# A change to a kernel

A Trainium2 kernel in raw Bass. Each change is traced through the code before it is run; then its result is given, and at the end why.

## The inputs

From the reference program:

~~~python
kernel_name = 'mk_adj_preln_d2_adj_r2_13adc2'
~~~

The reference program's inputs, by name, type and shape:

~~~text
x: float32 [2048, 512]
adj: float32 [2048, 2048]
L0_gnn_W_seq: float32 [512, 512]
L0_gnn_a1: float32 [32]
L0_gnn_a2: float32 [32]
L0_gnn_W_out: float32 [512, 512]
L0_gnn_b_out: float32 [512]
L1_gnn_adj_scaling_factor: float32 []
L1_gnn_weight: float32 [512, 512]
L1_gnn_wgt_alpha: float32 []
L1_gnn_act_alpha: float32 []
L1_gnn_act_alpha2: float32 []
~~~

## The kernel

This version passes the check below. Parts that the changes do not touch are left out, as marked.

~~~python
from contextlib import ExitStack
from types import SimpleNamespace
import concourse.bass as bass
from concourse import mybir
F32 = mybir.dt.float32
F16 = mybir.dt.float16
FP8 = mybir.dt.float8e4
U8 = mybir.dt.uint8
U32 = mybir.dt.uint32
ALU = mybir.AluOpType
ACT = mybir.ActivationFunctionType
AX_X = mybir.AxisListType.X
AX_XY = mybir.AxisListType.XY
RMAX = bass.bass_isa.ReduceOp.max
RADD = bass.bass_isa.ReduceOp.add
P = 128
SLOPE = 0.2
EPS = 1e-5
ACT_LEVELS = 15.0
WGT_LEVELS = 7.0
MAGIC = 1.5 * 2.0 ** 23
SHARP = 2.0 ** 100
ONE8 = 0x38
MONE8 = 0xB8
TWO8 = 0x40
H_SCALE = 2.0 ** 8
W_TOP = 2.0 ** 4
V_TOP = 2.0 ** 15
DEN_TOP = 2.0 ** 8
def gat_block_kernel(nc, x, adj, w_seq, a1, a2, w_out, b_out, adj_sf, w_l1, wgt_alpha, act_alpha, act_alpha2, out):
    N, D = x.shape
    DH = a1.shape[0]
    H = D // DH
    NT = N // P
    KC = D // P
    HP = 2
    NPAIR = H // HP
    NHALF = 2
    HN = N // NHALF
    HT = HN // P
    C = DH + 1
    HC = 2 * 2 * C
    WA = D + 2 * H
    JG = 4
    UG = NT // JG
    NG = HP * UG
    RING = NHALF * UG
    BODY = 2 * NHALF
    NU = NPAIR * NHALF
    HB = 4
    XG = 2
    XT = slice(XG * JG, XG * JG + JG)
    ACT_OF = [[2, 2, 3, 4, 0, 0, 4, 4], [3, 3, 3, 4, 0, 0, 4, 3]]
    ACT_PAIR = sum(sum(of) for of in ACT_OF)
    DVE_PAIR = NHALF * NG * JG - ACT_PAIR
    assert all(len(of) == NG and sum(of[HP * XG:HP * XG + HP]) == 0 for of in ACT_OF) and HT == 8 and N % (4 * P) == 0
    with ExitStack() as ctx:
        def sb(name, shape, dt):
            return ctx.enter_context(nc.sbuf_tensor(name, shape, dt))
        adjT = sb("adjT", [P, NT, N], U8)
        seqh = sb("seqh", [P, NT, H, DH], F32)
        region = sb("region", [P, 16384], F32)
        vparts = sb("vparts", [P, 2, NT, HP * HC], F16)
        s1row = sb("s1row", [P, NHALF, HP, HN], F32)
        wout16 = sb("wout16", [P, KC, 2, D], F16)
        wq = sb("wq", [P, KC, D], F16)
        vtmp = sb("vtmp", [P, 2, NT, HP, C], F32)
        sums = sb("sums", [P, 2, HT, HP, 2, C], F32)
        comb = sb("comb", [P, HT, HP, C], F32)
        rden = sb("rden", [P, HT, HP], F32)
        identf = sb("identf", [P, P], F32)
        identh = sb("identh", [P, P], F16)
        brow = sb("brow", [P, D], F32)
        s12 = sb("s12", [P, NT, 2 * H], F32)
        expab = sb("expab", [P, 2, NT, H], F32)
        denab = sb("denab", [P, 2, NT, H], F32)
        uvals = sb("uvals", [P, NT, H, 2], F32)
        tmpn = sb("tmpn", [P, NT, H], F32)
        tmps = sb("tmps", [P, NT, H], F32)
        negs2 = sb("negs2", [P, 2, HP, NT], F32)
        sharp2 = sb("sharp2", [P, 2, HP, NT], F32)
        early2 = sb("early2", [P, 2, HP, JG], F32)
        s1T = sb("s1T", [P, NT // 4, P], F32)
        maxes = sb("maxes", [P, H], F32)
        gmaxes = sb("gmaxes", [P, H], F32)
        deg = sb("deg", [P, NT], F32)
        empty = sb("empty", [P, NT], F32)
        fscale = sb("fscale", [P, NT], F32)
        par = sb("par", [P, 40], F32)
        lnst = sb("lnst", [P, 2, 6], F32)
        lnmv = sb("lnmv", [P, 2, 2], F32)
        lnve = sb("lnve", [P, 2], F32)
        lnrs = sb("lnrs", [P, 2], F32)
        lnrq = sb("lnrq", [P, 2], F32)
        lnnm = sb("lnnm", [P, 2], F32)
        def carver(start):
            at = [start]
            def carve(n):
                at[0] += n
                assert at[0] <= 16384
                return region[:, at[0] - n:at[0]]
            return carve
        masks8 = region[:].bitcast(U8).rearrange("p (s h t n) -> p s h t n", s=RING, h=HP, t=JG)
        masks = region[:].bitcast(FP8).rearrange("p (s h t n) -> p s h t n", s=RING, h=HP, t=JG)
        masksw = region[:].bitcast(U32).rearrange("p (s h t n) -> p s h t n", s=RING, h=HP, t=JG)
        adjTw = adjT[:].rearrange("p t n -> p (t n)").bitcast(U32).rearrange("p (t n) -> p t n", t=NT)
        adjT8 = adjT[:].rearrange("p t n -> p (t n)").bitcast(FP8).rearrange("p (t n) -> p t n", t=NT)
        diffw = wout16[:].rearrange("p c l n -> p (c l n)").bitcast(U32).rearrange("p (h t n) -> p h t n", h=HP, t=JG)
        diff = wout16[:].rearrange("p c l n -> p (c l n)").bitcast(FP8).rearrange("p (h t n) -> p h t n", h=HP, t=JG)
        carve = carver(16384 // RING)
        adjf = carve(2 * N).rearrange("p (b n) -> p b n", b=2)
        adjb = carve(N).bitcast(F16).rearrange("p (b n) -> p b n", b=2)
        xs = carve(2 * D).rearrange("p (b n) -> p b n", b=2)
        hf = carve(2 * D).rearrange("p (b n) -> p b n", b=2)
        h16 = carve(2 * D).bitcast(F16).rearrange("p (b l n) -> p b l n", b=2, l=2)
        wseq = carve(KC * WA).rearrange("p (c n) -> p c n", c=KC)
        wseq16 = carve(KC * WA).bitcast(F16).rearrange("p (c l n) -> p c l n", c=KC, l=2)
        hT = vtmp[:].rearrange("p a t h c -> p (a t h c)")[:, 0:HB * D].bitcast(F16).rearrange(
            "p (b l c n) -> p b l c n", b=HB, l=2, c=KC)
        vflat = vparts[:].rearrange("p a b c -> p (a b c)")
        prods = [v.rearrange("p (c h d) -> p c h d", c=KC, h=H) for v in (
            vflat[:, 0:2 * KC * D].bitcast(F32), sums[:].rearrange("p a t h k c -> p (a t h k c)")[:, 0:KC * D])]
        s1flat = s1row[:].rearrange("p a b c -> p (a b c)")
        wout = s1flat[:, 0:KC * D].rearrange("p (c n) -> p c n", c=KC)
        w1raw = s1flat[:, HP * HN:HP * HN + KC * D]
        wqflat = wq[:].rearrange("p c n -> p (c n)")
        tvals = comb[:].rearrange("p t h c -> p (t h c)")[:, 2 * DH:2 * DH + NT * H].rearrange("p (t h) -> p t h", t=NT)
        arow = comb[:].rearrange("p t h c -> p (t h c)")[:, 0:2 * DH].rearrange("p (a d) -> p a d", a=2)
        carve = carver(0)
        x1 = carve(NT * D).rearrange("p (t n) -> p t n", t=NT)
        supq = carve(NT * D // 2).bitcast(F16).rearrange("p (t n) -> p t n", t=NT)
        hidT = carve(2 * D).bitcast(F16).rearrange("p (b l c n) -> p b l c n", b=2, l=2, c=KC)
        zs = carve(2 * D).rearrange("p (b n) -> p b n", b=2)
        es = carve(2 * D).rearrange("p (b n) -> p b n", b=2)
        h2 = carve(2 * D).rearrange("p (b n) -> p b n", b=2)
        hid16 = vflat[:, 0:4 * D].rearrange("p (b l n) -> p b l n", b=2, l=2)
        qb = vflat[:, 4 * D:6 * D].rearrange("p (b n) -> p b n", b=2)
        qT = vflat[:, 6 * D:8 * D].rearrange("p (b c n) -> p b c n", b=2, c=KC)
        us = vflat[:, 9 * D:13 * D].bitcast(F32).rearrange("p (b n) -> p b n", b=2)
        outs = s1flat[:, 0:4 * D].rearrange("p (b n) -> p b n", b=4)
        bank = [ctx.enter_context(nc.psum_tensor(f"bank{i}", [P, 512], F32)) for i in range(8)]
        bank16 = [b[:].bitcast(F16).rearrange("p (t n) -> p t n", t=8) for b in bank]
        def pc(name):
            i = PAR.index(name)
            return par[:, i:i + 1]
        PAR = """adj_sf wgt_alpha act_alpha act_alpha2 minus_half minus_one minus_magic one w1_sum w1_total w1_nmean
            w1_ss w1_sstot w1_var w1_rstd w1_scale r_wa r_aa r_aa2 quant_scale deltas sup_scale r_sf sf_sf out_scale
            ws_part ws_max ws_c ws_r ws_back wo_part wo_max wo_c wo_r wo_scale v_bound v_r half_magic warm z_back""".split()
        names = """wseq_in arow_in par_in w1_in wout_in brow_in const_zero const_ready
            ws_part_ready ws_max_ready ws_chain wseq_scaled wseq_high wseq_split prod0 prod1 wa_summed wa_high wa_ready
            bn_done stats_ready ve_done rstd_done rq_done nm_ready h_ready hlow_ready hTp_ready hT_ready
            seqp_ready seq_done scorep_ready score_done adj_cast empty_done adj_fixed adjp_lo adjp_hi adjT_lo adjT_hi
            w1_sum_ready w1_total_ready w1_nmean_ready w1_ss_ready w1_sstot_ready w1_scale_ready w1_chain wq_ready
            params_ready param_chain s1Tp_ready s1T_copied s1_stored
            wo_part_ready wo_max_ready wo_high wo_ready zback_ready
            maxes_ready gmax_ready negs2_ready early_s2 prep_chain prep_dve prep_exp vals_ready u_ready
            s2_staged value_chain staged region_left mask_free act_masks masks_made masks_ready diff_ready
            bank_full evac_done comb_mul comb_add rden_done r_free gate
            x1_loaded hid_high hid_low hidp_ready hidT_ready zsum_ready z_ready e_ready r_ready x1_ready cbn_done
            cstats_ready cve crs crq cnm h2_ready qb_ready qTp_ready qT_ready supp_ready us_ready us_up sup_ready
            fin_full fin_done""".split()
        s = SimpleNamespace(**{n: ctx.enter_context(nc.semaphore(n)) for n in names})
        x_in = [ctx.enter_context(nc.semaphore(f"x_in{b}")) for b in range(2)]
        adj_in = [ctx.enter_context(nc.semaphore(f"adj_in{b}")) for b in range(2)]
        s1row_in = [ctx.enter_context(nc.semaphore(f"s1row_in{f}")) for f in range(NHALF)]
        out_done = [ctx.enter_context(nc.semaphore(f"out_done{b}")) for b in range(4)]
        s1_dram = nc.dram_tensor("s1_rows", (H, N), F32, kind="Internal").ap()
        def settled(eng):
            eng.sem_inc(s.gate)
        block = ctx.enter_context(nc.Block())
        A_STEPS = NT + 3
        SCORE_STEPS = [u + (4 if u < NT // 2 else 3 if u < NT - 2 else 2) for u in range(NT)]
        S1T_STEPS = [SCORE_STEPS[4 * c + 3] + 1 for c in range(NT // 4)]
        def score_tiles(step):
            return [u for u in range(NT) if SCORE_STEPS[u] == step]
        C_STEPS = NT + 8
        EARLY = {NT + 1: [(0, 8)], NT + 2: [(1, 9)], NT + 3: [(0, 10), (2, 8)], NT + 4: [(1, 11), (3, 8)],
                 NT + 5: [(2, 12), (0, 12)], NT + 6: [(3, 13), (1, 13)], NT + 7: [(0, 14), (2, 14)]}
        @block.sync
        def _(sp):
            sp.dma_start(xs[:, 0, :], x[0:P, :]).then_inc(x_in[0], 16)
            sp.dma_start(xs[:, 1, :], x[P:2 * P, :]).then_inc(x_in[1], 16)
            sp.dma_start(wseq[:, :, 0:D], w_seq.rearrange("(c p) n -> p c n", p=P)).then_inc(s.wseq_in, 16)
            for t in range(NT):
                if t >= 2:
                    sp.wait_ge(s.h_ready, t - 1)
                    sp.dma_start(xs[:, t % 2, :], x[t * P:(t + 1) * P, :]).then_inc(x_in[t % 2], 16)
                    sp.wait_ge(s.adj_cast, t - 1)
                sp.dma_start(adjf[:, t % 2, :], adj[t * P:(t + 1) * P, :]).then_inc(adj_in[t % 2], 16)
                if t == 1:
                    for a, v in enumerate((a1, a2)):
                        sp.dma_start(arow[:, a, :], v.rearrange("(a n) -> a n", a=1).broadcast_to((P, DH))).then_inc(s.arow_in, 16)
                    for n, v in (("adj_sf", adj_sf), ("wgt_alpha", wgt_alpha), ("act_alpha", act_alpha),
                                 ("act_alpha2", act_alpha2)):
                        sp.dma_start(pc(n), v.broadcast_to((P, 1))).then_inc(s.par_in, 16)
            def store_s1(c):
                sp.wait_ge(s.s1T_copied, c + 1)
                for g in range(4):
                    t = 4 * c + g
                    sp.dma_start(s1_dram[:, t * P:(t + 1) * P], s1T[2 * H * g:2 * H * g + H, c, :]).then_inc(s.s1_stored, 16)
            def row_load(f, pair):
                src = s1_dram[bass.ds(pair * HP, HP), f * HN:(f + 1) * HN]
                sp.dma_start(s1row[:, f, :, :], src.partition_broadcast(P)).then_inc(s1row_in[f], 16)
            for f in range(NHALF):
                for c in (2 * f, 2 * f + 1):
                    store_s1(c)
                sp.wait_ge(s.s1_stored, 16 * 8 * (f + 1))
                row_load(f, 0)
            with sp.Fori(1, NPAIR) as pair:
                for f in range(NHALF):
                    sp.wait_ge(s.masks_ready, pair * (2 * NG) + (f - 1) * NG)
                    row_load(f, pair)
            sp.dma_start(brow[:], b_out.rearrange("(a n) -> a n", a=1).broadcast_to((P, D))).then_inc(s.brow_in, 16)
            sp.wait_ge(s.masks_ready, (NU - 1) * NG)
            sp.dma_start(wout, w_out.rearrange("(c p) n -> p c n", p=P)).then_inc(s.wout_in, 16)
            sp.wait_ge(s.mask_free, RING + (NU - 1) * UG)
            for c in range(4):
                sp.dma_start(x1[:, 4 * c:4 * c + 4, :],
                             x.rearrange("(t p) n -> p t n", p=P)[:, 4 * c:4 * c + 4, :]).then_inc(s.x1_loaded, 16)
            sp.wait_ge(s.masks_ready, NU * NG)
            sp.dma_start(w1raw.rearrange("p (c n) -> p c n", c=KC),
                         w_l1.rearrange("(c p) n -> p c n", p=P)).then_inc(s.w1_in, 16)
            for t in range(NT):
                sp.wait_ge(s.fin_done, t + 1)
                sp.dma_start(out[t * P:(t + 1) * P, :], outs[:, t % 4, :]).then_inc(out_done[t % 4], 16)
            for b in range(4):
                sp.wait_ge(out_done[b], 16 * NT // 4)
        @block.gpsimd
        def _(pool):
            pool.memset(identf[:], 0.0).then_inc(s.const_zero, 1)
            pool.memset(identh[:], 0.0).then_inc(s.const_zero, 1)
            for n, v in (("minus_half", -0.5), ("minus_one", -1.0), ("minus_magic", -MAGIC), ("half_magic", MAGIC / 2), ("one", 1.0)):
                pool.memset(pc(n), v).then_inc(s.const_ready, 1)
# ... lines 234 to 251 left out
            def value_products():
                pool.wait_ge(s.wseq_scaled, 1)
                pool.wait_ge(s.arow_in, 32)
                wv = wseq[:, :, 0:D].rearrange("p c (h d) -> p c h d", h=H)
                for c in range(KC):
                    ins = pool.tensor_tensor(prods[1][:, c], wv[:, c], arow[:, 1:2, :].to_broadcast([P, H, DH]), ALU.mult)
                ins.then_inc(s.prod1, 1)
            links = [0]
            def link(ins):
                links[0] += 1
                ins.then_inc(s.param_chain, 1)
                pool.wait_ge(s.param_chain, links[0])
            def weight_scale():
                link(pool.tensor_scalar(pc("w1_var"), pc("w1_sstot"), 1.0 / (D * D - 1), None, ALU.mult))
                link(pool.tensor_tensor(pc("w1_rstd"), pc("w1_var"), pc("minus_half"), ALU.pow))
                link(pool.tensor_tensor(pc("r_wa"), pc("wgt_alpha"), pc("minus_one"), ALU.pow))
                pool.tensor_scalar(pc("w1_scale"), pc("w1_rstd"), pc("r_wa"), WGT_LEVELS, ALU.mult, ALU.mult
                                   ).then_inc(s.w1_scale_ready, 1)
            def layer2_scalars():
                pool.wait_ge(s.par_in, 64)
                link(pool.tensor_tensor(pc("r_aa"), pc("act_alpha"), pc("minus_one"), ALU.pow))
                link(pool.tensor_scalar(pc("quant_scale"), pc("r_aa"), ACT_LEVELS, None, ALU.mult))
                link(pool.tensor_tensor(pc("r_aa2"), pc("act_alpha2"), pc("minus_one"), ALU.pow))
                link(pool.tensor_scalar(pc("deltas"), pc("act_alpha"), pc("wgt_alpha"), 1.0 / WGT_LEVELS, ALU.mult, ALU.mult))
                link(pool.tensor_tensor(pc("sup_scale"), pc("deltas"), pc("r_aa2"), ALU.mult))
                link(pool.tensor_tensor(pc("r_sf"), pc("adj_sf"), pc("minus_one"), ALU.pow))
                link(pool.tensor_scalar(pc("sf_sf"), pc("r_sf"), pc("adj_sf"), -1.0 / ACT_LEVELS, ALU.mult, ALU.mult))
                pool.tensor_tensor(pc("out_scale"), pc("sf_sf"), pc("act_alpha2"), ALU.mult).then_inc(s.params_ready, 1)
# ... lines 280 to 298 left out
            VC = 3
            def stage_s2(pair, buf):
                heads = bass.ds(pair * HP, HP)
                pool.tensor_copy(negs2[:, buf].rearrange("p h t -> p t h"), tmpn[:, :, heads]).then_inc(s.s2_staged, 1)
                pool.tensor_copy(sharp2[:, buf].rearrange("p h t -> p t h"), tmps[:, :, heads]).then_inc(s.s2_staged, 1)
            def difference(unit, f):
                pool.wait_ge(s.masks_ready, unit * NG + HP * (XG + 1))
                if not isinstance(unit, int) or unit > 0:
                    pool.wait_ge(s.mask_free, unit * UG + (RING - UG + XG + 1))
                    settled(pool)
                for h in range(HP):
                    ins = pool.tensor_tensor(diffw[:, h], masksw[:, f * UG + XG, h],
                                             adjTw[:, XG * JG:(XG + 1) * JG, f * HN // 4:(f + 1) * HN // 4],
                                             ALU.add)
                ins.then_inc(s.diff_ready, 1)
# ... lines 314 to 377 left out
            def hidden_low(t):
                pool.wait_ge(s.hid_high, t + 1)
                if t >= 2:
                    pool.wait_ge(s.hidp_ready, t - 1)
                pool.tensor_tensor(hid16[:, t % 2, 1], seqh[:, t].rearrange("p h d -> p (h d)"), hid16[:, t % 2, 0],
                                   ALU.subtract).then_inc(s.hid_low, 1)
# ... lines 384 to 407 left out
        def _(act):
            for t in range(A_STEPS):
# ... lines 410 to 429 left out
                if t == NT:
                    act.wait_ge(s1row_in[0], 16)
                    act.wait_ge(s.early_s2, 1)
                    for h in range(HP):
                        for jt in range(ACT_OF[0][h]):
                            act.activation(masks[:, 0, h, jt, :], s1row[:, 0, h, :], ACT.Sigmoid, bias=early2[:, 1, h, jt:jt + 1],
                                           scale=SHARP, saturate=False).then_inc(s.act_masks, 1)
# ... lines 437 to 445 left out
            def act_unit(unit, s1_count, s2_count, w, f, first=0):
                act.wait_ge(s1row_in[f], s1_count)
                act.wait_ge(s.s2_staged, s2_count)
                for g in range(first, UG):
                    if g == XG:
                        continue
                    act.wait_ge(s.mask_free, unit * UG + (g + 1))
                    settled(act)
                    for h in range(HP):
                        for jt in range(ACT_OF[f][g * HP + h]):
                            act.activation(masks[:, f * UG + g, h, jt, :], s1row[:, f, h, :], ACT.Sigmoid,
                                           bias=sharp2[:, w, h, g * JG + jt:g * JG + jt + 1], scale=SHARP,
# ... lines 458 to 465 left out
            def hidden_high(t):
                act.wait_ge(s.r_free, NU if t < HT else NU + 1)
                if t >= 2:
                    act.wait_ge(s.hidp_ready, t - 1)
                    act.wait_ge(s.hid_low, t - 1)
                act.activation(hid16[:, t % 2, 0], seqh[:, t].rearrange("p h d -> p (h d)"), ACT.Copy).then_inc(s.hid_high, 1)
            act.wait_ge(s.zback_ready, 1)
            act.wait_ge(s.mask_free, RING + (NU - 1) * UG + XG + 1)
            act.activation(wout16[:, :, 0, :], wout, ACT.Copy, scale=pc("wo_scale")).then_inc(s.wo_high, 1)
            act.wait_ge(s.w1_in, 16)
# ... lines 476 to 484 left out
            for t in range(C_STEPS):
# ... lines 486 to 507 left out
                if 0 <= u < NT:
                    act.wait_ge(s.us_up, u + 1)
                    if u // JG == XG:
                        act.activation(supq[:, u, :], us[:, u % 2, :], ACT.Identity, bias=pc("half_magic"),
                                       scale=-0.5).then_inc(s.sup_ready, 1)
# ... lines 513 to 522 left out
        def _(dve):
            links = [0]
            def link(ins):
                links[0] += 1
                ins.then_inc(s.ws_chain, 1)
                dve.wait_ge(s.ws_chain, links[0])
            def scale_weights():
                dve.wait_ge(s.wseq_in, 16)
                dve.tensor_reduce(pc("ws_part"), wseq[:, :, 0:D], AX_XY, ALU.max, apply_absolute_value=True
                                  ).then_inc(s.ws_part_ready, 1)
                dve.wait_ge(s.ws_max_ready, 1)
                link(dve.tensor_scalar(pc("ws_c"), pc("ws_max"), 1e-30, None, ALU.max))
                link(dve.reciprocal(pc("ws_r"), pc("ws_c")))
                dve.tensor_scalar(pc("ws_back"), pc("ws_c"), 1.0 / (W_TOP * H_SCALE), None, ALU.mult)
                dve.tensor_scalar(wseq[:, :, 0:D], wseq[:, :, 0:D], pc("ws_r"), W_TOP, ALU.mult, ALU.mult
                                  ).then_inc(s.wseq_scaled, 1)
            def weights_low():
                dve.wait_ge(s.wseq_high, 1)
                dve.tensor_tensor(wseq16[:, :, 1, 0:D], wseq[:, :, 0:D], wseq16[:, :, 0, 0:D], ALU.subtract
                                  ).then_inc(s.wseq_split, 1)
            def times_a1():
                dve.wait_ge(s.arow_in, 32)
                dve.wait_ge(s.wseq_scaled, 1)
                wv = wseq[:, :, 0:D].rearrange("p c (h d) -> p c h d", h=H)
                for c in range(KC):
                    ins = dve.tensor_tensor(prods[0][:, c], wv[:, c], arow[:, 0:1, :].to_broadcast([P, H, DH]), ALU.mult)
                ins.then_inc(s.prod0, 1)
            def score_columns(a):
                dve.wait_ge((s.prod0, s.prod1)[a], 1)
                for c in range(KC):
                    ins = dve.tensor_reduce(wseq[:, c, D + a * H:D + (a + 1) * H], prods[a][:, c], AX_X, ALU.add)
                ins.then_inc(s.wa_summed, 1)
            def split_score_columns():
                dve.wait_ge(s.wa_summed, 2)
                dve.tensor_copy(wseq16[:, :, 0, D:WA], wseq[:, :, D:WA]).then_inc(s.wa_high, 1)
                dve.wait_ge(s.wa_high, 1)
                dve.tensor_tensor(wseq16[:, :, 1, D:WA], wseq[:, :, D:WA], wseq16[:, :, 0, D:WA], ALU.subtract
                                  ).then_inc(s.wa_ready, 1)
            def quantise_weights():
                dve.wait_ge(s.w1_scale_ready, 1)
                dve.tensor_scalar(w1raw, w1raw, pc("w1_nmean"), pc("w1_scale"), ALU.add, ALU.mult).then_inc(s.w1_chain, 1)
                dve.wait_ge(s.w1_chain, 1)
                dve.tensor_scalar(w1raw, w1raw, -WGT_LEVELS, WGT_LEVELS, ALU.max, ALU.min).then_inc(s.w1_chain, 1)
                dve.wait_ge(s.w1_chain, 2)
                dve.tensor_scalar(wqflat, w1raw, MAGIC, -MAGIC, ALU.add, ALU.add).then_inc(s.wq_ready, 1)
            def statistics(t):
                b = t % 2
                dve.wait_ge(x_in[b], 16 * (t // 2 + 1))
                dve.bn_stats(lnst[:, b, :], xs[:, b, :]).then_inc(s.bn_done, 1)
                dve.wait_ge(s.bn_done, t + 1)
                if t >= 2:
                    dve.wait_ge(s.nm_ready, t - 1)
                dve.bn_aggr(lnmv[:, b, :], lnst[:, b, :]).then_inc(s.stats_ready, 1)
            def own_masks(unit, w, f, g, h, early=False):
                for jt in range(ACT_OF[f][g * HP + h], JG):
                    dve.tensor_scalar(masks8[:, f * UG + g, h, jt, :], s1row[:, f, h, :],
                                      early2[:, 0, h, jt:jt + 1] if early else negs2[:, w, h, g * JG + jt:g * JG + jt + 1],
                                      float(TWO8 if g == XG else ONE8), ALU.is_ge, ALU.mult).then_inc(s.masks_made, 1)
            for t in range(A_STEPS):
                b = t % 2
                if t == 0:
                    statistics(0)
                if t + 1 < NT:
                    statistics(t + 1)
                if t == 0:
                    scale_weights()
                if t == 1:
                    times_a1()
                    weights_low()
                u = t - 3
                if 0 <= u < NT:
                    dve.wait_ge(s.seqp_ready, u + 1)
                    dve.tensor_scalar(seqh[:, u].rearrange("p h d -> p (h d)"), bank[2 + u % 2][:], pc("ws_back"), None,
                                      ALU.mult).then_inc(s.seq_done, 1)
                for u in score_tiles(t - 1):
                    dve.wait_ge(s.scorep_ready, u + 1)
                    dve.tensor_scalar(s12[:, u, :], bank[4 + 3 * (u % 2)][:, 0:2 * H], pc("ws_back"), None,
                                      ALU.mult).then_inc(s.score_done, 1)
                if t == NT - 2:
                    s2e = s12[:, 0:JG, H:H + HP].rearrange("p t h -> p h t")
                    dve.tensor_scalar(early2[:, 0], s2e, -1.0, None, ALU.mult)
                    dve.tensor_scalar(early2[:, 1], s2e, SHARP, None, ALU.mult).then_inc(s.early_s2, 1)
                if t < NT:
                    dve.wait_ge(s.adj_cast, t + 1)
                    dve.tensor_scalar(empty[:, t:t + 1], deg[:, t:t + 1], 0.5, None, ALU.is_lt).then_inc(s.empty_done, 1)
                    dve.wait_ge(s.empty_done, t + 1)
                    dve.tensor_scalar(adjb[:, b, :], adjb[:, b, :], empty[:, t:t + 1], None, ALU.add).then_inc(s.adj_fixed, 1)
                u = t - 1
                if 0 <= u < NT:
                    dve.wait_ge(s.hTp_ready, u + 1)
                    if u >= HB:
                        dve.wait_ge(s.scorep_ready, u - HB + 1)
                    dve.tensor_copy(hT[:, u % HB].rearrange("p l c n -> p (l c) n"), bank16[u % 2]).then_inc(s.hT_ready, 1)
                    dve.wait_ge(s.adjp_hi, u + 1)
                    columns = slice(u * P, (u + 1) * P)
                    dve.tensor_scalar(adjT[:, XT, columns], bank16[6][:, 0:JG], float(TWO8), None, ALU.mult)
                    dve.tensor_scalar(adjT[:, 12:16, columns], bank16[6][:, JG:8], float(MONE8), None, ALU.mult
                                      ).then_inc(s.adjT_hi, 1)
                if t == NT + 1:
                    dve.wait_ge(s1row_in[0], 16)
                    for h in range(HP):
                        own_masks(0, 0, 0, 0, h, early=True)
                if t == 2:
                    score_columns(0)
                if t == 3:
                    score_columns(1)
                    split_score_columns()
            dve.sem_inc(s.evac_done, HT)
            s1 = s12[:, :, 0:H]
            s2 = s12[:, :, H:2 * H]
            dve.wait_ge(s.score_done, NT)
            dve.tensor_reduce(maxes[:], s2.rearrange("p t h -> p h t"), AX_X, ALU.max).then_inc(s.maxes_ready, 1)
            dve.tensor_scalar(tmpn[:], s2, -1.0, None, ALU.mult).then_inc(s.negs2_ready, 1)
            dve.tensor_scalar(tmps[:], s2, SHARP, None, ALU.mult).then_inc(s.negs2_ready, 1)
            dve.tensor_scalar(pc("v_bound"), pc("ws_c"), float(D), 1.0, ALU.mult, ALU.max).then_inc(s.prep_chain, 1)
            dve.wait_ge(s.gmax_ready, 1)
            s2max = gmaxes[:].unsqueeze(1).to_broadcast([P, NT, H])
            dve.tensor_tensor(expab[:, 0], s2, s2max, ALU.subtract).then_inc(s.prep_chain, 1)
            dve.tensor_tensor(tvals, s1, s2max, ALU.add).then_inc(s.prep_chain, 1)
            dve.wait_ge(s.prep_chain, 3)
            dve.tensor_scalar(expab[:, 1], expab[:, 0], SLOPE, None, ALU.mult).then_inc(s.prep_dve, 1)
            dve.tensor_scalar(uvals[:, :, :, 0], tvals, 0.0, 1.0 - SLOPE, ALU.min, ALU.mult)
            dve.tensor_scalar(uvals[:, :, :, 1], tvals, 0.0, SLOPE - 1.0, ALU.max, ALU.mult).then_inc(s.prep_dve, 1)
            dve.reciprocal(pc("v_r"), pc("v_bound")).then_inc(s.prep_chain, 1)
            dve.wait_ge(s.prep_exp, 1)
            dve.wait_ge(s.prep_chain, 4)
            dve.tensor_scalar(denab[:], expab[:], DEN_TOP, None, ALU.mult).then_inc(s.vals_ready, 1)
            dve.wait_ge(s.vals_ready, 1)
            dve.tensor_scalar(expab[:], expab[:], pc("v_r"), V_TOP, ALU.mult, ALU.mult).then_inc(s.prep_chain, 1)
            dve.wait_ge(s.prep_chain, 5)
            for ab in (expab, denab):
                dve.tensor_scalar(ab[:, 0, XT], ab[:, 0, XT], 0.5, None, ALU.mult)
                ins = dve.tensor_scalar(ab[:, 1, XT], ab[:, 1, XT], -0.5, None, ALU.mult)
            ins.then_inc(s.vals_ready, 1)
            def split_wout():
                dve.wait_ge(s.wout_in, 16)
                dve.tensor_reduce(pc("wo_part"), wout, AX_XY, ALU.max, apply_absolute_value=True).then_inc(s.wo_part_ready, 1)
                dve.wait_ge(s.wo_max_ready, 1)
                link(dve.tensor_scalar(pc("wo_c"), pc("wo_max"), 1e-30, None, ALU.max))
                link(dve.reciprocal(pc("wo_r"), pc("wo_c")))
                dve.tensor_scalar(pc("z_back"), pc("wo_c"), pc("v_bound"), DEN_TOP / (V_TOP * W_TOP), ALU.mult, ALU.mult)
                dve.tensor_scalar(pc("wo_scale"), pc("wo_r"), W_TOP, None, ALU.mult).then_inc(s.zback_ready, 1)
            def split_wout_low():
                dve.wait_ge(s.wo_high, 1)
                dve.scalar_tensor_tensor(wout16[:, :, 1, :], wout, pc("wo_scale"), wout16[:, :, 0, :], ALU.mult, ALU.subtract
                                         ).then_inc(s.wo_ready, 1)
            def layer2_scales():
                dve.wait_ge(s.params_ready, 1)
                link(dve.tensor_scalar(fscale[:], empty[:], -1.0, 1.0, ALU.mult, ALU.add))
                dve.tensor_scalar(fscale[:], fscale[:], pc("out_scale"), None, ALU.mult)
                dve.wait_ge(s.brow_in, 16)
                dve.tensor_scalar(brow[:], brow[:], -1.0, None, ALU.add)
            def adjacency(pair, f, g, h):
                n = g * HP + h
                acts = f * sum(ACT_OF[0]) + sum(ACT_OF[f][:n + 1])
                dve.wait_ge(s.masks_made, pair * DVE_PAIR + (f * NG + n + 1) * JG - acts)
                dve.wait_ge(s.act_masks, pair * ACT_PAIR + acts)
                dve.tensor_tensor(masksw[:, f * UG + g, h], masksw[:, f * UG + g, h],
                                  adjTw[:, g * JG:(g + 1) * JG, f * HN // 4:(f + 1) * HN // 4],
                                  ALU.bitwise_and).then_inc(s.masks_ready, 1)
            def evacuate(unit, f, it):
                if it < HT - 1:
                    dve.wait_ge(s.bank_full, unit * (HT - 1) + (it + 1))
                else:
                    dve.wait_ge(s.mask_free, unit * UG + (UG + RING))
                dve.tensor_reduce(sums[:, f, it].rearrange("p h a c -> p (h a) c"),
                                  bank[it][:, 0:HP * HC].rearrange("p (k l c) -> p k c l", k=HP * 2, l=2),
                                  AX_X, ALU.add).then_inc(s.evac_done, 1)
            def reciprocals(unit):
                dve.wait_ge(s.comb_add, unit + 1)
                dve.reciprocal(rden[:], comb[:, :, :, DH]).then_inc(s.rden_done, 1)
            def unit_masks(unit, pair, w, f, evac, recip):
                dve.wait_ge(s1row_in[f], pair * 16 + 16)
                dve.wait_ge(s.s2_staged, pair * 2 + 2)
                for g in range(UG):
                    its = iter(range(HT)) if g == evac else iter(())
                    def two_evacuations():
                        for it in (next(its, None), next(its, None)):
                            if it is not None:
                                evacuate(unit - 1, 1 - f, it)
                    dve.wait_ge(s.mask_free, unit * UG + (g + 1))
                    own_masks(unit, w, f, g, 0)
                    if g == evac and (not isinstance(unit, int) or unit > 1):
                        dve.wait_ge(s.r_free, unit - 1)
                    two_evacuations()
                    if recip and f == 0 and g == XG:
                        reciprocals(unit - 2)
                    own_masks(unit, w, f, g, 1)
                    two_evacuations()
                    adjacency(pair, f, g, 0)
                    two_evacuations()
                    adjacency(pair, f, g, 1)
                    two_evacuations()
                    if recip and f == 1 and g == 0:
                        reciprocals(unit - 2)
            adjacency(0, 0, 0, 0)
            adjacency(0, 0, 0, 1)
            dve.wait_ge(s.s2_staged, 2)
            dve.wait_ge(s.mask_free, UG)
            for h in range(HP):
                own_masks(0, 0, 0, 1, h)
                own_masks(0, 0, 0, XG, h)
            for g, h in ((1, 0), (1, 1), (2, 0), (2, 1)):
                adjacency(0, 0, g, h)
            for h in range(HP):
                own_masks(0, 0, 0, 3, h)
            for h in range(HP):
                adjacency(0, 0, 3, h)
            dve.wait_ge(s.prep_exp, 2)
            dve.tensor_scalar(uvals[:, :, :, 1], uvals[:, :, :, 1], -1.0, None, ALU.mult).then_inc(s.u_ready, 1)
            unit_masks(1, 0, 0, 1, UG - 2, False)
            unit_masks(2, 1, 1, 0, UG - 1, True)
            unit_masks(3, 1, 1, 1, UG - 1, True)
            with dve.Fori(1, NPAIR // 2) as body:
                for j in range(BODY):
                    unit_masks(body * BODY + j, body * 2 + j // NHALF, j // NHALF, j % NHALF, UG - 1, True)
            reciprocals(NU - 2)
            split_wout()
            layer2_scales()
            dve.wait_ge(s.r_free, NU)
            for it in range(HT):
                if it == HT // 2:
                    split_wout_low()
                evacuate(NU - 1, 1, it)
            for t in range(C_STEPS):
                if t == 4:
                    quantise_weights()
                if t == 5:
                    reciprocals(NU - 1)
                u = t - 3
                if 0 <= u < NT:
                    dve.wait_ge(s.e_ready, u + 1)
                    dve.wait_ge(s.r_ready, u + 1)
                    dve.scalar_tensor_tensor(x1[:, u, :], es[:, u % 2, :], 1.0, x1[:, u, :], ALU.min, ALU.add).then_inc(s.x1_ready, 1)
                    dve.wait_ge(s.x1_ready, u + 1)
                    dve.bn_stats(lnst[:, u % 2, :], x1[:, u, :]).then_inc(s.cbn_done, 1)
                    dve.wait_ge(s.cbn_done, u + 1)
                    if u >= 2:
                        dve.wait_ge(s.cnm, u - 1)
                    dve.bn_aggr(lnmv[:, u % 2, :], lnst[:, u % 2, :]).then_inc(s.cstats_ready, 1)
                u = t - 2
                if 0 <= u < NT:
                    dve.wait_ge(s.zsum_ready, u + 1)
                    if u >= 2:
                        dve.wait_ge(s.e_ready, u - 1)
                    dve.scalar_tensor_tensor(zs[:, u % 2, :], bank[2 + u % 2][:], pc("z_back"), brow[:], ALU.mult, ALU.add
                                             ).then_inc(s.z_ready, 1)
                    dve.wait_ge(s.z_ready, u + 1)
                    dve.wait_ge(s.x1_loaded, 64)
                    dve.scalar_tensor_tensor(x1[:, u, :], zs[:, u % 2, :], -1.0, x1[:, u, :], ALU.max, ALU.add).then_inc(s.r_ready, 1)
                u = t - 4
                if 0 <= u < NT:
                    dve.wait_ge(s.h2_ready, u + 1)
                    if u >= 2:
                        dve.wait_ge(s.qTp_ready, u - 1)
                    dve.tensor_scalar(qb[:, u % 2, :], h2[:, u % 2, :], MAGIC, -MAGIC, ALU.add, ALU.add).then_inc(s.qb_ready, 1)
                u = t - 5
                if 0 <= u < NT:
                    dve.wait_ge(s.qTp_ready, u + 1)
                    if u >= 2:
                        dve.wait_ge(s.supp_ready, u - 1)
                    dve.tensor_scalar(qT[:, u % 2], bank16[4 + u % 2][:, 0:KC, :], ACT_LEVELS, None, ALU.min).then_inc(s.qT_ready, 1)
                u = t - 7
                if 0 <= u < NT:
                    dve.wait_ge(s.us_ready, u + 1)
                    dve.tensor_scalar(us[:, u % 2, :], us[:, u % 2, :], ACT_LEVELS, MAGIC, ALU.min, ALU.add).then_inc(s.us_up, 1)
            for t in range(NT):
                dve.wait_ge(s.fin_full, t + 1)
                if t >= 4:
                    dve.wait_ge(out_done[t % 4], 16 * (t // 4))
                dve.scalar_tensor_tensor(outs[:, t % 4, :], bank[t % 8][:], fscale[:, t:t + 1], x1[:, t, :],
                                         ALU.mult, ALU.add).then_inc(s.fin_done, 1)
        @block.tensor
        def _(pe):
            THREE = ((0, 0), (0, 1), (1, 0))
            def copies_s1T(step):
                return sum(st <= step for st in S1T_STEPS)
            pe.wait_ge(s.const_ready, 7)
            for t in range(A_STEPS):
                if t in S1T_STEPS:
                    c = S1T_STEPS.index(t)
                    pe.wait_ge(s.score_done, sum(st < t for st in SCORE_STEPS))
                    pe.transpose(bank[7][:, 256:256 + P],
                                 s12[:, 4 * c:4 * c + 4, :].rearrange("p t k -> p (t k)"), identf[:]).then_inc(s.s1Tp_ready, 1)
                u = t - 1
                if 0 <= u < NT:
                    pe.wait_ge(s.hlow_ready, u + 1)
                    if u >= 2:
                        pe.wait_ge(s.hT_ready, u - 1)
                    for part in range(2):
                        for c in range(KC):
                            ins = pe.transpose(bank16[u % 2][:, part * KC + c, :], h16[:, u % 2, part, c * P:(c + 1) * P],
                                               identh[:])
                    ins.then_inc(s.hTp_ready, 1)
                    pe.wait_ge(s.adj_fixed, u + 1)
                    for half, (full, done) in enumerate(((s.adjp_lo, s.adjT_lo), (s.adjp_hi, s.adjT_hi))):
                        if u >= 1:
                            pe.wait_ge(done, u)
                        for j in range(8):
                            key = 8 * half + j
                            ins = pe.transpose(bank16[5 + half][:, j, :], adjb[:, u % 2, key * P:(key + 1) * P], identh[:])
                        ins.then_inc(full, 1)
                for u in score_tiles(t):
                    pe.wait_ge(s.hT_ready, u + 1)
                    pe.wait_ge(s.wa_ready, 1)
                    if u % 2 == 1 and copies_s1T(t) > 0:
                        pe.wait_ge(s.s1T_copied, copies_s1T(t))
                    if u >= 2:
                        pe.wait_ge(s.score_done, u - 1)
                    for c in range(KC):
                        for n, (a, b) in enumerate(THREE):
                            ins = pe.matmul(bank[4 + 3 * (u % 2)][:, 0:2 * H], hT[:, u % HB, a, c, :],
                                            wseq16[:, c, b, D:WA], start=c == 0 and n == 0, stop=c == KC - 1 and n == 2)
                    ins.then_inc(s.scorep_ready, 1)
                u = t - 2
                if 0 <= u < NT:
                    pe.wait_ge(s.hT_ready, u + 1)
                    pe.wait_ge(s.wseq_split, 1)
                    if u >= 2:
                        pe.wait_ge(s.seq_done, u - 1)
                    for c in range(KC):
                        for n, (a, b) in enumerate(THREE):
                            ins = pe.matmul(bank[2 + u % 2][:], hT[:, u % HB, a, c, :], wseq16[:, c, b, 0:D],
                                            start=c == 0 and n == 0, stop=c == KC - 1 and n == 2)
                    ins.then_inc(s.seqp_ready, 1)
            pe.wait_ge(s.seq_done, NT)
            pe.wait_ge(s.s1T_copied, NT // 4)
            pe.wait_ge(s.adjT_lo, NT)
            pe.wait_ge(s.adjT_hi, NT)
            pe.transpose(bank[7][:, 0:P], identf[:], identf[:]).then_inc(s.region_left, 1)
            pe.wait_ge(s.region_left, 1)
            pe.sem_inc(s.mask_free, RING)
            with pe.Fori(0, NPAIR // 2) as body:
                for j in range(BODY):
                    w, f = j // NHALF, j % NHALF
                    unit = body * BODY + j
                    parts_b = vparts[:, w].rearrange("p t (h a n) -> p t h a n", h=HP, a=2)
                    for g in range(UG):
                        pe.wait_ge(s.masks_ready, unit * NG + HP * (g + 1))
                        pe.wait_ge(s.staged, body * (2 * UG) + (w * UG + g + 1))
                        if g == XG:
                            pe.wait_ge(s.diff_ready, unit + 1)
                        for it in range(HT):
                            if g == 0:
                                pe.wait_ge(s.evac_done, unit * HT + (it + 1))
                            if g == 0 or it == 0:
                                settled(pe)
                            out_b = bank[it][:, 0:HP * HC].rearrange("p (h a n) -> p h a n", h=HP, a=2)
                            tile = slice(it * P, (it + 1) * P)
                            for jt in range(JG):
                                key = g * JG + jt
                                if g == XG:
                                    for h in range(HP):
                                        for a, m in enumerate((masks[:, f * UG + g, h, jt, tile], diff[:, h, jt, tile])):
                                            ins = pe.matmul(out_b[:, h, a, :], m, parts_b[:, key, h, a, :],
                                                            start=False, stop=False, skip_group_check=True)
                                    continue
                                for h in range(HP):
                                    pe.matmul(bank[it][:, h * HC:(h + 1) * HC],
                                              masks[:, f * UG + g, h, jt, it * P:(it + 1) * P],
                                              vparts[:, w, key, h * HC:(h + 1) * HC],
                                              start=key == 0 and h == 0, stop=False, skip_group_check=True)
                                ins = pe.matmul(out_b[:, :, 1, :], adjT8[:, key, f * HN + it * P:f * HN + (it + 1) * P],
                                                parts_b[:, key, :, 1, :], start=False, stop=key == NT - 1,
                                                skip_group_check=True)
                            if g == UG - 1 and it < HT - 1:
                                ins.then_inc(s.bank_full, 1)
                        ins.then_inc(s.mask_free, 1)
            added = [0] * NT
            def aggregate(t, upto):
                pe.wait_ge(s.sup_ready, upto)
                for jt in range(added[t], upto):
                    ins = pe.matmul(bank[t % 8][:], adjT8[:, jt, t * P:(t + 1) * P], supq[:, jt, :],
                                    start=jt == 0, stop=jt == NT - 1)
                if upto == NT:
                    ins.then_inc(s.fin_full, 1)
                added[t] = upto
            pe.wait_ge(s.wo_ready, 1)
            for t in range(C_STEPS):
                u = t - 5
                if 0 <= u < NT:
                    pe.wait_ge(s.qb_ready, u + 1)
# ... lines 905 to 956 left out
_INS = ["x", "adj", "L0_gnn_W_seq", "L0_gnn_a1", "L0_gnn_a2", "L0_gnn_W_out", "L0_gnn_b_out",
        "L1_gnn_adj_scaling_factor", "L1_gnn_weight", "L1_gnn_wgt_alpha", "L1_gnn_act_alpha", "L1_gnn_act_alpha2"]
def kernel(**inputs):
# ... lines 960 to 964 left out
    for name in _INS:
# ... lines 966 to 969 left out
        args.append(nc.dram_tensor(f"in_{name}", a.shape, mybir.dt.from_np(a.dtype), kind="ExternalInput").ap())
    n, d = inputs["x"].shape
    args.append(nc.dram_tensor("out_x", (n, d), F32, kind="ExternalOutput").ap())
# ... lines 973 to 976 left out
~~~

## The check

Each version is built for the chip and then run in the instruction-level simulator with its race detector on. The run must end, and the outputs must be finite and agree with the reference within bounds. A version can fail by a data race, a semaphore race, a deadlock, NaN or inf, wrong values, a read of memory that it has not written, or a refusal by the build. The simulator fills memory that was never written with NaN and refuses most reads of bytes that still belong to an earlier tile.

## Change 1, to the kernel above

~~~diff
--- before.py
+++ after.py
@@ -50,7 +50,7 @@
     HB = 4
     XG = 2
     XT = slice(XG * JG, XG * JG + JG)
-    ACT_OF = [[2, 2, 3, 4, 0, 0, 4, 4], [3, 3, 3, 4, 0, 0, 4, 3]]
+    ACT_OF = [[3, 3, 3, 3, 0, 0, 3, 4], [3, 3, 4, 3, 0, 0, 4, 3]]
     ACT_PAIR = sum(sum(of) for of in ACT_OF)
     DVE_PAIR = NHALF * NG * JG - ACT_PAIR
     assert all(len(of) == NG and sum(of[HP * XG:HP * XG + HP]) == 0 for of in ACT_OF) and HT == 8 and N % (4 * P) == 0
@@ -719,9 +719,9 @@
             adjacency(0, 0, 0, 1)
             dve.wait_ge(s.s2_staged, 2)
             dve.wait_ge(s.mask_free, UG)
-            for h in range(HP):
-                own_masks(0, 0, 0, 1, h)
-                own_masks(0, 0, 0, XG, h)
+            for g in (1, XG):
+                for h in range(HP):
+                    own_masks(0, 0, 0, g, h)
             for g, h in ((1, 0), (1, 1), (2, 0), (2, 1)):
                 adjacency(0, 0, g, h)
             for h in range(HP):
~~~

### Trace

1. The diff, in order.
   - Hunk 1 changes the `ACT_OF` rows, that is, which `masks` tiles (f, g, h, jt) ACT writes and which DVE writes. It touches the counts behind `act_masks` and `masks_made`, `ACT_PAIR`, `DVE_PAIR`, and the assert.
   - Hunk 2 changes the DVE order in unit 0 from (1,0),(XG,0),(1,1),(XG,1) to (1,0),(1,1),(XG,0),(XG,1). It touches ring slots 1 and 2 and the order of `masks_made`.

2. Totals. Row 0 was 2+2+3+4+0+0+4+4 = 19 and is now 3+3+3+3+0+0+3+4 = 19. Row 1 was 20 and is now 3+3+4+3+0+0+4+3 = 20. `ACT_PAIR` stays 39. `DVE_PAIR` = 2·8·4 − 39 = 25. With XG = 2 the assert examines entries 4 and 5, which are 0 in both rows, and both lengths are 8. The build-time assert holds.

3. Does each adjacency wait in unit 0 cover its own tiles? DVE's shares for f = 0 are now 1,1,1,1,4,4,1,0. The wait value is `(f * NG + n + 1) * JG - acts`.
   - n=0: 4−3 = 1.
   - n=1: 8−6 = 2.
   - n=2: 12−9 = 3.
   - n=3: 16−12 = 4.
   - n=4: 20−12 = 8.
   - n=5: 24−12 = 12.
   - n=6: 28−15 = 13.
   - n=7: 32−19 = 13.
   
   These are prefix sums in (g,h) order, so issue order must follow (g,h).

4. Issue order in unit 0. The early calls make n=0 and n=1 (counts 1, 2). The new loop makes n=2 (3), n=3 (4), n=4 (8), n=5 (12). Then `own_masks(0, 0, 0, 3, h)` makes one tile (13) and none. Every wait matches its prefix. Under the old loop, n=3's tile would come after XG's four, while a wait of 4 could already be met; hunk 2 removes that mismatch. The Trainium skill's PSUM page calls the VectorE queue strict FIFO, and the increments ride on the engine instructions themselves, so a count of 4 means the first four tiles have completed.

5. Are slots 1 and 2 free at the new writes? `dve.wait_ge(s.mask_free, UG)` still stands before the loop and PE adds RING = 8 after `region_left`. `s2_staged` ≥ 2 also stands before it, so `negs2[:, 0]` is ready for every g. Reordering inside these waits exposes nothing.

6. The early ACT part. ACT now makes jt 0..2 for h = 0 and 1, six tiles in slot 0. The bias `early2[:, 1, h, jt:jt + 1]` has JG = 4 columns, all written under `early_s2`, on which ACT waits. DVE begins at jt = 3, column 3 of `early2[:, 0]`. Slot 0 is region words 0..2047 and the phase-one carver starts at 16384//8 = 2048, so the extra tiles overlap no staging buffer. DVE's reads of `early2[:, 0]` come after later self-waits such as `empty_done` at t = NT−1, whose increments follow the writes on the same queue. Both readers are ordered.

7. Does `act_masks` keep matching? Adjacency n=0 waits for 3, n=1 for 6, n=2 for 9, n=3 for 12, n=6 for 15, n=7 for 19. ACT writes 3,3, then `act_unit` goes g, h, jt, skipping XG, whose share is zero. The printed loop takes its range from `ACT_OF[f][g * HP + h]`, the same table. The tail of `act_unit` and its callers are left out, so nothing is claimed about them.

8. Half 1, pair 0. DVE shares are 1,1,0,1,4,4,0,1, totalling 12; 13+12 = 25 agrees. At g=1, h=0 the wait is (8+3)·4 − (19+10) = 15, and DVE has made 13+1+1+0 = 15. ACT must reach 29. At h=1: 48−32 = 16, made 16. The last, n=7: 64−39 = 25. In `unit_masks` both heads are made before either adjacency, so a zero share for h=0 cannot make DVE wait on its own later work.

9. A middle unit: pair 3, f=0, g=3, h=1 waits `masks_made` 75+13 and `act_masks` 117+19. The f=0 prefix supplies exactly these. The last pair behaves alike because only the pair multiple changes.

10. Are two writers on one tile, or a reload under a reader, possible? ACT's range ends where DVE's starts, from the same entry. Both wait `mask_free` at unit·UG+g+1. `row_load` waits for `masks_ready` through the whole previous unit with that f; those adjacencies needed all 19 or 20 ACT tiles and all DVE tiles. Reads of `s1row` are therefore over. `stage_values` callers are left out.

11. Values. A tile moved between engines is either sigmoid at SHARP = 2^100, giving 0 or 1.0 in FP8, or `ONE8` = 0x38 times a comparison, the same byte. Only an exact tie differs. XG tiles, which need `TWO8`, stay wholly with DVE. The aggregation sees the same masks.

12. Weighing. The riskiest access is adjacency (1,1) in unit 0, reading the DVE tile it now has; the reordered loop with wait value 4 closes it. No deadlock, race or value fault follows from the printed lines. The remaining doubt is the omitted lines that may use the split. The forecast is a pass.

Verdict before the run: it passes the check (chance of passing: 93 in 100).

### Result

The version passed the check.

## Why change 1 passed

A near version failed with a data race:

~~~text
RaceCondition: Single-core race (core 0)
READ(region) without proper synchronization with prior op WRITE(region) which is DVE instruction #192, but this READ is only synchronized with DVE instructions through #188.
Prior Instruction I-2314 : DVE TensorScalarPtr out=[dt.uint8@region_set+15360:[[65536, 128], [1, 1024]]] in=[dt.float32@s1row_set+1024:[[4096, 128], [1, 1024]], dt.float32@negs2_set+23:[[64, 128], [1, 1]], 56] op0=AluOpType.is_ge reverse0=False op1=AluOpType.mult reverse1=False apply_transpose=False is_tensor_scalar_addr=False is_scalar_tensor_tensor=False is_tensor_tensor_scan=False negate_second_output=False  update:S[masks_made]++1
[cut]
~~~

From that version to this one:

~~~diff
--- before.py
+++ after.py
@@ -720,7 +720,7 @@
             dve.wait_ge(s.s2_staged, 2)
             dve.wait_ge(s.mask_free, UG)
-            for h in range(HP):
-                own_masks(0, 0, 0, 1, h)
-                own_masks(0, 0, 0, XG, h)
+            for g in (1, XG):
+                for h in range(HP):
+                    own_masks(0, 0, 0, g, h)
             for g, h in ((1, 0), (1, 1), (2, 0), (2, 1)):
                 adjacency(0, 0, g, h)
~~~

The weak place is unit 0. `adjacency` waits for a count, `(f * NG + n + 1) * JG - acts`, so DVE's tiles must be issued in (g, h) order. With the new row 0, the waits for (1,0), (1,1), (2,0) and (2,1) are 3, 4, 8 and 12. The loop `for g in (1, XG):` makes them in that order: the lone tile of (1,1) is the fourth, and a count of 4 covers it.

The near version issued (1,0), (XG,0), (1,1), (XG,1). The fourth increment was then the first XG tile, and the tile of (1,1) was the eighth. Its message fits: the write at `region_set+15360` is slot 1 (8192) + h = 1 (4096) + jt = 3 (3072), with `negs2_set+23` and 56, which is `ONE8`. The read is ordered only through DVE #188, while the write is #192, four later. The reader is cut from the message; it is likely `adjacency(0, 0, 1, 1)`.

The kernel before the change had the same loop order safely, because `ACT_OF[0][3]` was 4 and DVE made no tile for (1,1); its wait was 16 − 11 = 5, already made by (0,0), (0,1) and (1,0). The rule comes from the code: a wait on a shared counter proves a tile only when its count cannot be reached without that tile's increment.

The trace in hindsight. The forecast was right. Step 4 decided it: it places the tile of (1,1) after XG's four under the old loop, with a wait of 4 already met, which is the near version's race. Steps 3, 8 and 9 recount correctly.

Step 10 is false in "Both wait `mask_free` at unit·UG+g+1". In unit 0 the early slot 0 writes of both engines have no `mask_free` wait, and DVE's later unit 0 tiles wait for `UG` = 4. Slot 0 is kept apart by `carver(16384 // RING)`, as step 6 says.

Steps 7 and 10 leaned on partly left-out lines, the tail and callers of `act_unit` and the callers of `stage_values`; the pass settles, for the simulator, the doubt that these lines disagree with the new split. The chip is not run.

To carry over. When a change moves tiles between two engines whose waits are computed as prefix counts of a shared semaphore, list the issue order of every specially ordered unit and check that each wait's count includes the tile it guards, especially where a share rises from zero.
